# A change to a kernel

A Trainium2 kernel in Tile for eight cores. Each change is traced through the code before it is run; then its result is given, and at the end why.

## The inputs

From the reference program:

~~~python
kernel_name = 'mk_flamingo_gated_d1_seqx_r4_6d0349'
~~~

The reference program's inputs, by name, type and shape, before any split over the cores:

~~~text
x: bfloat16 [4, 512, 256]
ctx_1024: bfloat16 [4, 1024, 256]
g_xattn: bfloat16 [1]
g_ffn: bfloat16 [1]
L0_xattn_Wq: bfloat16 [256, 256]
L0_xattn_bq: bfloat16 [256]
L0_xattn_Wk: bfloat16 [256, 256]
L0_xattn_bk: bfloat16 [256]
L0_xattn_Wv: bfloat16 [256, 256]
L0_xattn_bv: bfloat16 [256]
L0_xattn_Wo: bfloat16 [256, 256]
L0_xattn_bo: bfloat16 [256]
L0_ffn_gate_w: bfloat16 [256, 8]
L0_ffn_gate_b: bfloat16 [8]
L0_ffn_sw1: bfloat16 [1, 256, 512]
L0_ffn_sb1: bfloat16 [1, 512]
L0_ffn_sw2: bfloat16 [1, 256, 256]
L0_ffn_sb2: bfloat16 [1, 256]
L0_ffn_rw1: bfloat16 [8, 256, 512]
L0_ffn_rb1: bfloat16 [8, 512]
L0_ffn_rw2: bfloat16 [8, 256, 256]
L0_ffn_rb2: bfloat16 [8, 256]
~~~

## The kernel

This version passes the check below.

~~~python
import numpy as np
import concourse.bass as bass
from concourse import mybir
from concourse.libnrt import (
    PhysicalAddress,
    get_dma_mask_from_physical,
    logical_to_physical_core_id,
)
BF = mybir.dt.bfloat16
FP = mybir.dt.float32
FR = mybir.dt.float32r
HF = mybir.dt.float16
AF = mybir.ActivationFunctionType
ALU = mybir.AluOpType
P = 128
NE = 9
def input_shard_spec():
    return {
        "x": (("core_a", "core_b"), "hbm", None),
        "ctx_1024": (("core_a", "core_b"), None, None),
    }
def kernel(tc, ins, outs):
    nc = tc.nc
    out = outs[0].rearrange("b s d -> (b s) d")
    with (
        tc.tile_pool(name="const", bufs=1) as cp,
        tc.tile_pool(name="work", bufs=2) as wp,
        tc.tile_pool(name="ptp", bufs=4) as ptp,
        tc.tile_pool(name="ps_o", bufs=1, space=bass.MemoryType.PSUM) as ps_o,
        tc.tile_pool(name="ps_w", bufs=3, space=bass.MemoryType.PSUM) as ps_w,
        tc.manual_schedule(),
    ):
        body(tc, nc, ins, out, cp, wp, ptp, ps_o, ps_w)
def body(tc, nc, ins, out, cp, wp, ptp, ps_o, ps_w):
    ps_s = None
    def bank(shape, dt=FP):
        return ps_w.tile(shape, dt, tag="w", name="w")
    def const(shape, dt, name):
        return cp.tile(shape, dt, name=name)
    row = lambda n: ins[n].rearrange("(a b) -> a b", a=1)
    half = lambda n: ins[n].rearrange("(c p) d -> p c d", p=P)
    x_sb = const([P, 2, 256], BF, "x_sb")
    ctx = const([P, 8, 256], BF, "ctx")
    wn = {n: const([P, 2, 256], BF, "wn_" + n) for n in ("Wk", "Wq", "Wv", "Wo")}
    xs = ins["x"][0].rearrange("(h p) d -> p h d", p=P)
    cs = ins["ctx_1024"][0].rearrange("(k p) d -> p k d", p=P)
    nc.sync.dma_start(out=x_sb[:, 0, :], in_=xs[:, 0, :])
    nc.scalar.dma_start(out=wn["Wk"][:], in_=half("L0_xattn_Wk"))
    nc.sync.dma_start(out=ctx[:, 0:2, :], in_=cs[:, 0:2, :])
    nc.scalar.dma_start(out=wn["Wq"][:], in_=half("L0_xattn_Wq"))
    nc.sync.dma_start(out=ctx[:, 2:4, :], in_=cs[:, 2:4, :])
    nc.sync.dma_start(out=ctx[:, 4:8, :], in_=cs[:, 4:8, :])
    nc.sync.dma_start(out=wn["Wv"][:], in_=half("L0_xattn_Wv"))
    nc.sync.dma_start(out=x_sb[:, 1, :], in_=xs[:, 1, :])
    nc.sync.dma_start(out=wn["Wo"][:], in_=half("L0_xattn_Wo"))
    nc.scalar.preload_act_table(AF.Exp)
    ident32 = const([P, P], FP, "ident32")
    ident = const([P, P], BF, "ident")
    identh = const([P, P], HF, "identh")
    hm8 = const([P, 8], FP, "hm8")
    hm = const([P, 4], FP, "hm")
    nc.gpsimd.memset(ident32[:], 1.0)
    nc.gpsimd.affine_select(out=ident32[:], in_=ident32[:], compare_op=ALU.is_equal, fill=0.0, base=0, pattern=[[-1, P]], channel_multiplier=1)
    idle = const([P, 512], BF, "idle")
    nc.vector.memset(idle[:], 0.0)
    brow = const([P, 3, 256], BF, "brow")
    nc.vector.memset(brow[:], 0.0)
    nc.gpsimd.dma_start(out=brow[0:1, 0, :], in_=row("L0_xattn_bq"))
    nc.gpsimd.dma_start(out=brow[0:1, 1, :], in_=row("L0_xattn_bv"))
    nc.gpsimd.memset(hm8[:], 1.0)
    nc.gpsimd.affine_select(out=hm8[:], in_=hm8[:], compare_op=ALU.is_ge, fill=0.0, base=0, pattern=[[-16, 8]], channel_multiplier=1)
    nc.gpsimd.affine_select(out=hm8[:], in_=hm8[:], compare_op=ALU.is_ge, fill=0.0, base=15, pattern=[[16, 8]], channel_multiplier=-1)
    nc.gpsimd.tensor_tensor(hm[:], hm8[:, 0:4], hm8[:, 4:8], op=ALU.add)
    mhalf = const([P, 1], FP, "mhalf")
    nc.vector.memset(mhalf[:], -0.5)
    ebase = const([P, 8], FP, "ebase")
    nc.vector.memset(ebase[:], float(np.e))
    nc.vector.tensor_copy(ident[:], ident32[:])
    nc.vector.tensor_copy(identh[:], ident32[:])
    V = const([P, 8, 16, 17], BF, "V")
    nc.vector.memset(V[:, :, :, 16:17], 1.0)
    b1_pad = const([P, 512], BF, "b1_pad")
    b2_pad = const([P, 256], BF, "b2_pad")
    nc.vector.memset(b1_pad[:], 0.0)
    nc.vector.memset(b2_pad[:], 0.0)
    one0 = lambda n: ident[:, 0:1].to_broadcast([P, n])
    gts = const([P, 2], BF, "gts")
    gateb = const([P, 8], BF, "gateb")
    gatew = const([P, 2, 8], BF, "gatew")
    w1 = const([P, 2, NE, 512], BF, "w1")
    w2 = const([P, 2, NE, 256], BF, "w2")
    nc.sync.dma_start(out=brow[0:1, 2, :], in_=row("L0_xattn_bo"))
    nc.sync.dma_start(out=gts[:, 0:1], in_=row("g_xattn").to_broadcast([P, 1]))
    nc.sync.dma_start(out=gts[:, 1:2], in_=row("g_ffn").to_broadcast([P, 1]))
    nc.sync.dma_start(out=gateb[:], in_=row("L0_ffn_gate_b").to_broadcast([P, 8]))
    nc.sync.dma_start(out=gatew[:], in_=ins["L0_ffn_gate_w"].rearrange("(c p) e -> p c e", p=P))
    nc.sync.dma_start(out=b1_pad[0:8, :], in_=ins["L0_ffn_rb1"][:, :])
    nc.sync.dma_start(out=b1_pad[8:9, :], in_=ins["L0_ffn_sb1"][:, :])
    nc.sync.dma_start(out=b2_pad[0:8, :], in_=ins["L0_ffn_rb2"][:, :])
    nc.sync.dma_start(out=b2_pad[8:9, :], in_=ins["L0_ffn_sb2"][:, :])
    for c in range(2):
        nc.sync.dma_start(out=w1[:, c, 8, :], in_=ins["L0_ffn_sw1"][0][c * P:(c + 1) * P, :])
    for c in range(2):
        nc.sync.dma_start(out=w1[:, c, 0:8, :], in_=ins["L0_ffn_rw1"][:, c * P:(c + 1) * P, :].rearrange("e p f -> p e f"))
    for c in range(2):
        nc.sync.dma_start(out=w2[:, c, 8, :], in_=ins["L0_ffn_sw2"][0][c * P:(c + 1) * P, :])
        nc.sync.dma_start(out=w2[:, c, 0:8, :], in_=ins["L0_ffn_rw2"][:, c * P:(c + 1) * P, :].rearrange("e p f -> p e f"))
    def norm_a(src):
        st = wp.tile([P, 6], FP, tag="st", name="st")
        mv = wp.tile([P, 2], FP, tag="mv", name="mv")
        ve = wp.tile([P, 1], FP, tag="ve", name="ve")
        rs = wp.tile([P, 1], FP, tag="rs", name="rs")
        nc.vector.bn_stats(st[:], src)
        nc.vector.bn_aggr(mv[:], st[:])
        nc.vector.tensor_scalar(ve[:], mv[:, 1:2], 1e-5, None, op0=ALU.add)
        nc.gpsimd.tensor_tensor(rs[:], ve[:], mhalf[:], op=ALU.pow)
        return mv, rs
    def norm_b(src, dst, mr):
        nc.vector.tensor_scalar(dst, src, mr[0][:, 0:1], mr[1][:], op0=ALU.subtract, op1=ALU.mult)
    wT = {n: const([P, 2, 256], BF, "wT_" + n) for n in ("Wk", "Wq", "Wv")}
    woR = const([P, 2, 256], FR, "woR")
    ctxT = const([P, 2, 1024], BF, "ctxT")
    KT = const([P, 2, 1024], BF, "KT")
    QX = const([P, 2, 2, 4, P], BF, "QX")
    xn = const([P, 2, 256], HF, "xn")
    xnT = const([P, 2, 2, P], HF, "xnT")
    def t_weight(n, copy, pt=None):
        pt = bank([P, 2, 256], BF) if pt is None else pt
        for o in range(2):
            for c in range(2):
                nc.tensor.transpose(pt[:, c, o * P:(o + 1) * P], wn[n][:, o, c * P:(c + 1) * P], ident[:])
        copy(wT[n][:] if n in wT else woR[:], pt[:])
    def t_ctx(k0, k1, copy, pt=None):
        n = (k1 - k0) * P
        pt = bank([P, 2, n], BF) if pt is None else pt
        for c in range(2):
            for k in range(k0, k1):
                nc.tensor.transpose(pt[:, c, (k - k0) * P:(k - k0 + 1) * P], ctx[:, k, c * P:(c + 1) * P], ident[:])
        copy(ctxT[:, :, k0 * P:k1 * P], pt[:])
    Nx = {}
    def t_x(h):
        Nx[h] = norm_a(x_sb[:, h, :])
    def t_x1(h):
        norm_b(x_sb[:, h, :], xn[:, h, :], Nx[h])
    def t_x2(h):
        pt = bank([P, 2, P], HF)
        for c in range(2):
            nc.tensor.transpose(pt[:, c, :], xn[:, h, c * P:(c + 1) * P], identh[:])
        nc.vector.tensor_copy(xnT[:, h, :, :], pt[:])
    def proj_k(m, k0, k1, copy):
        n = (k1 - k0) * P
        pk = bank([P, n])
        for c in range(2):
            nc.tensor.matmul(pk[:], lhsT=wT["Wk"][:, c, m * P:(m + 1) * P], rhs=ctxT[:, c, k0 * P:k1 * P], start=c == 0, stop=c == 1)
        copy(KT[:, m, k0 * P:k1 * P], pk[:])
    Qp = {}
    def proj_q(m, hv, key=0):
        pq = Qp[m, hv, key] = bank([P, P])
        nc.tensor.matmul(pq[:], lhsT=brow[:, 0, m * P:(m + 1) * P], rhs=one0(P), start=True, stop=False)
        for c in range(2):
            nc.tensor.matmul(pq[:], lhsT=wT["Wq"][:, c, m * P:(m + 1) * P], rhs=xnT[:, hv, c, :], start=False, stop=c == 1)
    def expand_q(m, hv, hs, key=0, act=False):
        for h in hs:
            if act:
                nc.scalar.activation(QX[:, m, hv, h, :], Qp[m, hv, key][:], AF.Copy, scale=hm[:, h:h + 1])
            else:
                nc.vector.tensor_scalar(QX[:, m, hv, h, :], Qp[m, hv, key][:], hm[:, h:h + 1], None, op0=ALU.mult)
    def proj_v(k2, copy):
        pv = bank([P, 2, 256])
        for i in range(2):
            kt = 2 * k2 + i
            for c in range(2):
                nc.tensor.matmul(pv[:, i, :], lhsT=ctxT[:, c, kt * P:(kt + 1) * P], rhs=wT["Wv"][:, c, :], start=c == 0, stop=c == 1)
        copy(
            V[:, 2 * k2:2 * k2 + 2, :, 0:16].rearrange("p a h d -> p (a h) d"),
            pv[:].rearrange("p a (h d) -> p (a h) d", d=16))
    def order(g):
        hv, r = divmod(g, 16)
        pair, r = divmod(r, 4)
        m, i = divmod(r, 2)
        return hv, m, 2 * pair + i
    Sb, Pb, Ob = {}, {}, {}
    def score(g):
        hv, m, kt = order(g)
        S = Sb[g] = ps_s.tile([P, 2, 4, P], FP, tag="S", name="S")
        for i in range(2):
            r = slice(64 * i, 64 * i + 64)
            nc.tensor.matmul(S[:, i, :, :], lhsT=KT[r, m, kt * P:(kt + 1) * P], rhs=QX[r, m, hv, :, :], start=True, stop=True, tile_position=(64 * i, 0))
    def expo(g):
        Pb[g] = ptp.tile([P, 8, P], BF, tag="pt", name="pt")
        nc.scalar.activation(Pb[g][:], Sb.pop(g)[:].rearrange("p a b q -> p (a b) q"), AF.Exp, scale=0.25)
    def pv(g):
        hv, m, kt = order(g)
        if g % 16 == 0:
            Ob[hv] = ps_o.tile([P, 16, 17], FP, tag="O", name="O")
        O, pt = Ob[hv], Pb.pop(g)
        for h in range(8):
            head = m * 8 + h
            nc.tensor.matmul(O[:, head, :], lhsT=pt[:, h, :], rhs=V[:, kt, head, :], start=g % 16 == 0 and h == 0, stop=kt == 7, skip_group_check=True)
    tg = const([P, 2], FP, "tg")
    D = [dict() for _ in range(2)]
    dv_copy = nc.vector.tensor_copy
    ac_copy = nc.scalar.copy
    b1c = const([P, 4, NE], FP, "b1c")
    hb1 = const([P, 2, NE], FP, "hb1")
    bvB = const([P, 2, P], FR, "bvB")
    def bias_cols():
        pb = bank([P, 4, NE])
        for f in range(4):
            nc.tensor.matmul(pb[:, f, :], lhsT=b1_pad[:, f * P:(f + 1) * P], rhs=ident[:, 0:NE], start=True, stop=True)
        nc.vector.tensor_copy(b1c[:], pb[:])
        nc.vector.tensor_scalar(hb1[:], pb[:, 0:2, :], 0.5, None, op0=ALU.mult)
        pv_ = bank([P, 2, P])
        for c in range(2):
            nc.tensor.matmul(pv_[:, c, :], lhsT=brow[:, 1, c * P:(c + 1) * P], rhs=one0(P), start=True, stop=True)
        nc.vector.tensor_copy(bvB[:], pv_[:])
    def out_a(hv):
        O = Ob[hv]
        rc = wp.tile([P, 16], FP, tag="rc", name="rc")
        nc.vector.reciprocal(rc[:], O[:, :, 16])
        at = D[hv]["at"] = wp.tile([P, 16, 16], FP, tag="at", name="at")
        nc.vector.tensor_tensor(at[:], O[:, :, 0:16], rc[:].unsqueeze(2).to_broadcast([P, 16, 16]), op=ALU.mult)
    def out_b(hv):
        pa = bank([P, 2, P])
        for c in range(2):
            nc.tensor.transpose(pa[:, c, :], D[hv]["at"][:, 8 * c:8 * c + 8, :].rearrange("p h d -> p (h d)"), ident32[:])
        aT = D[hv]["aT"] = wp.tile([P, 2, P], FR, tag="aT", name="aT")
        dv_copy(aT[:], pa[:])
    def out_c0(hv):
        po = D[hv]["po"] = bank([P, 256])
        nc.tensor.matmul(po[:], lhsT=one0(P), rhs=brow[:, 2, :], start=True, stop=False)
        for c in range(2):
            nc.tensor.matmul(po[:], lhsT=bvB[:, c, :], rhs=woR[:, c, :], start=False, stop=False)
    def out_c(hv):
        po = D[hv]["po"]
        for c in range(2):
            nc.tensor.matmul(po[:], lhsT=D[hv]["aT"][:, c, :], rhs=woR[:, c, :], start=False, stop=c == 1)
        x1 = D[hv]["x1"] = wp.tile([P, 256], FP, tag="x1", name="x1")
        nc.vector.scalar_tensor_tensor(x1[:], po[:], tg[:, 0:1], x_sb[:, hv, :], op0=ALU.mult, op1=ALU.add)
        D[hv]["mr"] = norm_a(x1[:])
    def out_c2(hv):
        xn2 = D[hv]["xn2"] = wp.tile([P, 256], HF, tag="xn2", name="xn2")
        norm_b(D[hv]["x1"][:], xn2[:], D[hv]["mr"])
    def out_d(hv):
        px = bank([P, 2, P], HF)
        for c in range(2):
            nc.tensor.transpose(px[:, c, :], D[hv]["xn2"][:, c * P:(c + 1) * P], identh[:])
        xT = D[hv]["xT"] = wp.tile([P, 2, P], HF, tag="xT", name="xT")
        dv_copy(xT[:], px[:])
    def gate_a(hv):
        xT = D[hv]["xT"]
        pg = bank([P, 8])
        for c in range(2):
            nc.tensor.matmul(pg[:], lhsT=xT[:, c, :], rhs=gatew[:, c, :], start=c == 0, stop=c == 1)
        lg = wp.tile([P, 8], FP, tag="lg", name="lg")
        nc.vector.tensor_tensor(lg[:], pg[:], gateb[:], op=ALU.add)
        m8 = wp.tile([P, 8], FP, tag="m8", name="m8")
        nc.vector.max(m8[:], lg[:])
        ld = wp.tile([P, 8], FP, tag="ld", name="ld")
        nc.vector.tensor_scalar(ld[:], lg[:], m8[:, 0:1], None, op0=ALU.subtract)
        ex = wp.tile([P, 8], FP, tag="ex", name="ex")
        nc.gpsimd.tensor_tensor(ex[:], ebase[:], ld[:], op=ALU.pow)
        mk = wp.tile([P, 8], FP, tag="mk", name="mk")
        nc.vector.tensor_scalar(mk[:], lg[:], m8[:, 1:2], None, op0=ALU.is_ge)
        D[hv].update(ex=ex, mk=mk)
    def gate_b(hv):
        ex, mk = D[hv]["ex"], D[hv]["mk"]
        sm = wp.tile([P, 1], FP, tag="sm", name="sm")
        nc.vector.tensor_reduce(sm[:], ex[:], axis=mybir.AxisListType.X, op=ALU.add)
        rm = wp.tile([P, 1], FP, tag="rm", name="rm")
        nc.vector.reciprocal(rm[:], sm[:])
        cw = cws[hv]
        nc.vector.scalar_tensor_tensor(cw[:, 0:8], ex[:], rm[:], mk[:], op0=ALU.mult, op1=ALU.mult)
    def gate_c(hv):
        cw = cws[hv]
        cwB = D[hv]["cwB"] = wp.tile([P, 8, P], BF, tag="cwB", name="cwB")
        for q in range(2):
            pb = bank([P, 4, P])
            for e in range(4):
                nc.tensor.matmul(pb[:, e, :], lhsT=cw[:, 4 * q + e:4 * q + e + 1].to_broadcast([P, P]), rhs=ident[:], start=True, stop=True)
            (ac_copy if hv else dv_copy)(cwB[:, 4 * q:4 * q + 4, :], pb[:])
        pw = bank([NE, P], BF)
        nc.tensor.transpose(pw[:], cw[:], ident[:])
        nc.vector.tensor_copy(cwT[hv][0:NE, :], pw[:])
    cws = [const([P, NE], BF, "cw%d" % i) for i in range(2)]
    cwT = [const([P, P], BF, "cwT%d" % i) for i in range(2)]
    H = [const([P, NE, 2, P], BF, "H%d" % i) for i in range(2)]
    yo = [const([P, 256], BF, "yo%d" % i) for i in range(2)]
    AB = {}
    def up(e, hv, ab=None):
        ab = AB[e, hv] = bank([P, 4, P]) if ab is None else ab
        for f in range(4):
            for c in range(2):
                nc.tensor.matmul(ab[:, f, :], lhsT=w1[:, c, e, f * P:(f + 1) * P], rhs=D[hv]["xT"][:, c, :], start=c == 0, stop=c == 1)
    def act(e, hv):
        act_1(e, hv)
        act_2(e, hv)
    def act_1(e, hv):
        ab = AB[e, hv]
        sg = wp.tile([P, 2, P], BF, tag="sg", name="sg")
        th = wp.tile([P, 2, P], BF, tag="th", name="th")
        for f in range(2):
            nc.scalar.activation(th[:, f, :], ab[:, f, :], AF.Tanh, bias=hb1[:, f, e:e + 1], scale=0.5)
        nc.gpsimd.tensor_scalar(sg[:], th[:], 0.5, 0.5, op0=ALU.mult, op1=ALU.add)
        if e < 8:
            cb = D[hv]["cwB"][:, e:e + 1, :].to_broadcast([P, 2, P])
            nc.vector.tensor_tensor(sg[:], sg[:], cb, op=ALU.mult)
        ss = D[hv]["ss", e] = wp.tile([P, 2, P], BF, tag="ss", name="ss")
        for f in range(2):
            nc.vector.scalar_tensor_tensor(ss[:, f, :], ab[:, f, :], b1c[:, f, e:e + 1], sg[:, f, :], op0=ALU.add, op1=ALU.mult)
    def act_2(e, hv):
        ab, ss = AB.pop((e, hv)), D[hv]["ss", e]
        for f in range(2):
            nc.vector.scalar_tensor_tensor(H[hv][:, e, f, :], ab[:, 2 + f, :], b1c[:, 2 + f, e:e + 1], ss[:, f, :], op0=ALU.add, op1=ALU.mult)
    def act_s(e, hv):
        ab = AB[e, hv]
        sg = D[hv]["sg", e] = wp.tile([P, 2, P], BF, tag="sgs", name="sg", bufs=4)
        for f in range(2):
            nc.scalar.activation(sg[:, f, :], ab[:, f, :], AF.Silu, bias=b1c[:, f, e:e + 1])
    def act_h(e, hv):
        ab, sg = AB.pop((e, hv)), D[hv]["sg", e]
        for f in range(2):
            nc.vector.scalar_tensor_tensor(H[hv][:, e, f, :], ab[:, 2 + f, :], b1c[:, 2 + f, e:e + 1], sg[:, f, :], op0=ALU.add, op1=ALU.mult)
    def act_w(e, hv, eng=None):
        cb = D[hv]["cwB"][:, e:e + 1, :].to_broadcast([P, 2, P])
        (eng or nc.vector).tensor_tensor(H[hv][:, e], H[hv][:, e], cb, op=ALU.mult)
    def down(hv, es, last=False):
        y = D[hv]["y"]
        for e in es:
            for f in range(2):
                nc.tensor.matmul(y[:], lhsT=H[hv][:, e, f, :], rhs=w2[:, f, e, :], start=False, stop=last and e == es[-1] and f == 1)
    def down_start(hv):
        y = D[hv]["y"] = ps_o.tile([P, 256], FP, tag="O", name="y") if hv == 0 else bank([P, 256])
        nc.tensor.matmul(y[:], lhsT=cwT[hv][:], rhs=b2_pad[:], start=True, stop=False)
    def finish(hv):
        nc.vector.scalar_tensor_tensor(yo[hv][:], D[hv]["y"][:], tg[:, 1:2], D[hv]["x1"][:], op0=ALU.mult, op1=ALU.add)
    ps_cm = tc.tile_pool(name="ps_s", bufs=2, space=bass.MemoryType.PSUM)
    ps_s = ps_cm.__enter__()
    junk = ps_o.tile([P, 512], FP, tag="O", name="junk")
    for _ in range(5):
        nc.tensor.matmul(junk[:], lhsT=idle[:, 0:P], rhs=idle[:], start=True, stop=True)
    pa = ps_s.tile([P, 2, 2, 512], BF, tag="S", name="pa")
    pb = ps_s.tile([P, 2, 2, 512], BF, tag="S", name="pb")
    sub = lambda t, i: t[:, i].rearrange("p a n -> p (a n)")[:, 0:512].rearrange("p (c n) -> p c n", c=2)
    t_x(0)
    t_weight("Wk", ac_copy, sub(pa, 0))
    t_x1(0)
    t_ctx(0, 2, dv_copy, sub(pb, 0))
    t_weight("Wq", ac_copy)
    t_x2(0)
    proj_k(0, 0, 2, ac_copy)
    proj_q(0, 0)
    proj_q(0, 0, 1)
    expand_q(0, 0, (0, 1))
    expand_q(0, 0, (2, 3), key=1, act=True)
    score(0)
    score(1)
    proj_q(1, 0)
    proj_k(1, 0, 2, dv_copy)
    expand_q(1, 0, range(4))
    t_weight("Wv", dv_copy)
    t_ctx(2, 4, dv_copy)
    recv = const([P, 2, 8, 256], BF, "recv")
    nc.gpsimd.memset(recv[:], 0.0)
    for hv in range(2):
        nc.gpsimd.memset(cwT[hv][:], 0.0)
        nc.gpsimd.memset(cws[hv][:, 8:9], 1.0)
    fill = {g: [] for g in range(33)}
    add = lambda g, f, *a, **k: fill[g].append(lambda: f(*a, **k))
    add(0, proj_v, 0, dv_copy)
    add(0, proj_k, 0, 2, 4, dv_copy)
    add(1, proj_k, 1, 2, 4, dv_copy)
    add(2, t_ctx, 4, 6, dv_copy)
    add(2, proj_v, 1, dv_copy)
    add(3, proj_k, 0, 4, 6, dv_copy)
    add(4, proj_k, 1, 4, 6, dv_copy)
    add(5, t_ctx, 6, 8, dv_copy)
    add(6, proj_v, 2, dv_copy)
    add(7, proj_k, 0, 6, 8, dv_copy)
    add(8, proj_k, 1, 6, 8, dv_copy)
    add(9, proj_v, 3, dv_copy)
    add(3, t_x, 1)
    add(5, t_x1, 1)
    add(6, t_x2, 1)
    add(9, proj_q, 0, 1)
    add(9, expand_q, 0, 1, range(4))
    add(11, proj_q, 1, 1)
    add(11, expand_q, 1, 1, range(4))
    add(12, lambda: nc.scalar.activation(tg[:], gts[:], AF.Tanh))
    add(12, t_weight, "Wo", dv_copy)
    add(14, bias_cols)
    add(16, out_a, 0)
    add(17, out_b, 0)
    add(16, out_c0, 0)
    add(18, out_c, 0)
    add(20, out_c2, 0)
    add(21, out_d, 0)
    add(22, gate_a, 0)
    add(24, gate_b, 0)
    add(25, gate_c, 0)
    for g, e in ((22, 8), (24, 0), (26, 1), (27, 2), (29, 3), (30, 4)):
        add(g, up, e, 0)
        add(g + (3 if e == 0 else 2), act_1, e, 0)
        if e != 4:
            add(g + (3 if e == 0 else 2), act_2, e, 0)
    for g in range(32):
        expo(g)
        if g + 2 < 32:
            score(g + 2)
        if g:
            pv(g - 1)
        for f in fill[g]:
            f()
    pv(31)
    out_c0(1)
    out_a(1)
    ps_cm.__exit__(None, None, None)
    with tc.tile_pool(name="ps_t", bufs=4, space=bass.MemoryType.PSUM, reuse_waits="tile") as ps_t:
        def up_w(e, hv):
            ab = AB[e, hv] = ps_t.tile([P, 4, P], FP, tag="t", name="t")
            up(e, hv, ab)
        up_w(5, 0)
        for f in fill[32]:
            f()
        nc.scalar.preload_act_table(AF.Silu)
        act_s(5, 0)
        out_b(1)
        act_2(4, 0)
        up_w(6, 0)
        act_s(6, 0)
        out_c(1)
        act_h(5, 0)
        up_w(7, 0)
        act_s(7, 0)
        out_c2(1)
        act_w(5, 0, nc.gpsimd)
        act_h(6, 0)
        down_start(0)
        down(0, [8, 0, 1, 2, 3])
        out_d(1)
        gate_a(1)
        act_w(6, 0, nc.gpsimd)
        act_h(7, 0)
        act_w(7, 0, nc.gpsimd)
        for e in (8, 0, 1):
            up_w(e, 1)
            act_s(e, 1)
            act_h(e, 1)
        gate_b(1)
        up_w(2, 1)
        act_s(2, 1)
        act_h(2, 1)
        up(3, 1)
        gate_c(1)
        act_s(3, 1)
        act_h(3, 1)
        down(0, [4, 5, 6, 7], True)
        act_w(0, 1)
        act_w(1, 1, nc.gpsimd)
        up_w(4, 1)
        act_s(4, 1)
        act_h(4, 1)
        act_w(2, 1)
        act_w(3, 1, nc.gpsimd)
        up_w(5, 1)
        act_s(5, 1)
        act_h(5, 1)
        act_w(4, 1, nc.gpsimd)
        finish(0)
        down_start(1)
        down(1, [8, 0])
        up_w(6, 1)
        act_s(6, 1)
        act_h(6, 1)
        act_w(5, 1)
        up_w(7, 1)
        act_s(7, 1)
        act_w(6, 1)
        act_h(7, 1)
        act_w(7, 1)
        down(1, [1, 2, 3, 4, 5, 6, 7], True)
        finish(1)
    groups = [list(range(8))]
    with tc.collective(replica_groups=groups, shared_outs=[recv[:]], sems=2) as cc:
        for arm in tc.SwitchCoreId([mybir.EngineType.Pool]):
            rank = arm.logical % 8
            base = arm.logical - rank
            root = logical_to_physical_core_id(base, arm.node_id_4)
            pa = PhysicalAddress.from_phys(root, node_id=arm.node_id_4)
            if not rank:
                cc.wait_entry_barrier(synchronizes=[recv[:]])
            for hv in range(2):
                if rank:
                    cc.remote_dma(
                        recv[:, hv, rank, :], yo[hv][:],
                        remote_sem=cc.sems[hv], pid=pa.pnc, routing_id=pa.rid,
                        dma_engine_mask=get_dma_mask_from_physical(int(arm) % 128, root))
                else:
                    total = sum(
                        bin(get_dma_mask_from_physical(logical_to_physical_core_id(base + r, arm.node_id_4), root)).count("1")
                        for r in range(1, 8))
                    cc.wait_inc(cc.sems[hv], total, acquire=[recv[:]])
    ov = out.rearrange("(r h p) d -> h p r d", r=8, h=2)
    for hv in range(2):
        nc.sync.dma_start(out=ov[hv][:, 0, :], in_=yo[hv][:])
        nc.sync.dma_start(out=ov[hv][:, 1:8, :], in_=recv[:, hv, 1:8, :])
~~~

## The check

Each version is built for the chip and then run in the instruction-level simulator with its race detector on. The run must end, and the outputs must be finite and agree with the reference within bounds. A version can fail by a data race, a semaphore race, a deadlock, NaN or inf, wrong values, a read of memory that it has not written, or a refusal by the build. The simulator fills memory that was never written with NaN and refuses most reads of bytes that still belong to an earlier tile. Tile gives a tile its slot at its first write; tiles of one tag take their slots in the order in which the code first writes them, while other ready work may be reordered; a deadlock over slots is found when the kernel is built.

## Change 1, to the kernel above

~~~diff
--- before.py
+++ after.py
@@ -63,7 +63,7 @@
     nc.gpsimd.affine_select(out=ident32[:], in_=ident32[:], compare_op=ALU.is_equal, fill=0.0, base=0, pattern=[[-1, P]], channel_multiplier=1)
     idle = const([P, 512], BF, "idle")
     nc.vector.memset(idle[:], 0.0)
-    brow = const([P, 3, 256], BF, "brow")
+    brow = const([P, 4, 256], BF, "brow")
     nc.vector.memset(brow[:], 0.0)
     nc.gpsimd.dma_start(out=brow[0:1, 0, :], in_=row("L0_xattn_bq"))
     nc.gpsimd.dma_start(out=brow[0:1, 1, :], in_=row("L0_xattn_bv"))
@@ -85,14 +85,13 @@
     nc.vector.memset(b2_pad[:], 0.0)
     one0 = lambda n: ident[:, 0:1].to_broadcast([P, n])
     gts = const([P, 2], BF, "gts")
-    gateb = const([P, 8], BF, "gateb")
     gatew = const([P, 2, 8], BF, "gatew")
     w1 = const([P, 2, NE, 512], BF, "w1")
     w2 = const([P, 2, NE, 256], BF, "w2")
     nc.sync.dma_start(out=brow[0:1, 2, :], in_=row("L0_xattn_bo"))
     nc.sync.dma_start(out=gts[:, 0:1], in_=row("g_xattn").to_broadcast([P, 1]))
     nc.sync.dma_start(out=gts[:, 1:2], in_=row("g_ffn").to_broadcast([P, 1]))
-    nc.sync.dma_start(out=gateb[:], in_=row("L0_ffn_gate_b").to_broadcast([P, 8]))
+    nc.sync.dma_start(out=brow[0:1, 3, 0:8], in_=row("L0_ffn_gate_b"))
     nc.sync.dma_start(out=gatew[:], in_=ins["L0_ffn_gate_w"].rearrange("(c p) e -> p c e", p=P))
     nc.sync.dma_start(out=b1_pad[0:8, :], in_=ins["L0_ffn_rb1"][:, :])
     nc.sync.dma_start(out=b1_pad[8:9, :], in_=ins["L0_ffn_sb1"][:, :])
@@ -220,8 +219,8 @@
         nc.vector.reciprocal(rc[:], O[:, :, 16])
         at = D[hv]["at"] = wp.tile([P, 16, 16], FP, tag="at", name="at")
         nc.vector.tensor_tensor(at[:], O[:, :, 0:16], rc[:].unsqueeze(2).to_broadcast([P, 16, 16]), op=ALU.mult)
-    def out_b(hv):
-        pa = bank([P, 2, P])
+    def out_b(hv, pa=None):
+        pa = bank([P, 2, P]) if pa is None else pa
         for c in range(2):
             nc.tensor.transpose(pa[:, c, :], D[hv]["at"][:, 8 * c:8 * c + 8, :].rearrange("p h d -> p (h d)"), ident32[:])
         aT = D[hv]["aT"] = wp.tile([P, 2, P], FR, tag="aT", name="aT")
@@ -249,11 +248,10 @@
         dv_copy(xT[:], px[:])
     def gate_a(hv):
         xT = D[hv]["xT"]
-        pg = bank([P, 8])
-        for c in range(2):
-            nc.tensor.matmul(pg[:], lhsT=xT[:, c, :], rhs=gatew[:, c, :], start=c == 0, stop=c == 1)
-        lg = wp.tile([P, 8], FP, tag="lg", name="lg")
-        nc.vector.tensor_tensor(lg[:], pg[:], gateb[:], op=ALU.add)
+        lg = bank([P, 8])
+        nc.tensor.matmul(lg[:], lhsT=one0(P), rhs=brow[:, 3, 0:8], start=True, stop=False)
+        for c in range(2):
+            nc.tensor.matmul(lg[:], lhsT=xT[:, c, :], rhs=gatew[:, c, :], start=False, stop=c == 1)
         m8 = wp.tile([P, 8], FP, tag="m8", name="m8")
         nc.vector.max(m8[:], lg[:])
         ld = wp.tile([P, 8], FP, tag="ld", name="ld")
@@ -278,7 +276,7 @@
             pb = bank([P, 4, P])
             for e in range(4):
                 nc.tensor.matmul(pb[:, e, :], lhsT=cw[:, 4 * q + e:4 * q + e + 1].to_broadcast([P, P]), rhs=ident[:], start=True, stop=True)
-            (ac_copy if hv else dv_copy)(cwB[:, 4 * q:4 * q + 4, :], pb[:])
+            (ac_copy if hv and q else dv_copy)(cwB[:, 4 * q:4 * q + 4, :], pb[:])
         pw = bank([NE, P], BF)
         nc.tensor.transpose(pw[:], cw[:], ident[:])
         nc.vector.tensor_copy(cwT[hv][0:NE, :], pw[:])
@@ -317,6 +315,13 @@
         sg = D[hv]["sg", e] = wp.tile([P, 2, P], BF, tag="sgs", name="sg", bufs=4)
         for f in range(2):
             nc.scalar.activation(sg[:, f, :], ab[:, f, :], AF.Silu, bias=b1c[:, f, e:e + 1])
+    def act_v(e, hv):
+        ab = AB.pop((e, hv))
+        sb = D[hv]["sb", e] = wp.tile([P, 2, P], BF, tag="sbs", name="sb", bufs=4)
+        for f in range(2):
+            nc.scalar.activation(sb[:, f, :], ab[:, 2 + f, :], AF.Identity, bias=b1c[:, 2 + f, e:e + 1])
+    def act_hv(e, hv):
+        nc.vector.tensor_tensor(H[hv][:, e], D[hv]["sb", e][:], D[hv]["sg", e][:], op=ALU.mult)
     def act_h(e, hv):
         ab, sg = AB.pop((e, hv)), D[hv]["sg", e]
         for f in range(2):
@@ -400,9 +405,8 @@
     add(25, gate_c, 0)
     for g, e in ((22, 8), (24, 0), (26, 1), (27, 2), (29, 3), (30, 4)):
         add(g, up, e, 0)
-        add(g + (3 if e == 0 else 2), act_1, e, 0)
-        if e != 4:
-            add(g + (3 if e == 0 else 2), act_2, e, 0)
+        if e not in (3, 4):
+            add(g + (3 if e == 0 else 2), act, e, 0)
     for g in range(32):
         expo(g)
         if g + 2 < 32:
@@ -414,65 +418,77 @@
     pv(31)
     out_c0(1)
     out_a(1)
+    act_1(3, 0)
     ps_cm.__exit__(None, None, None)
     with tc.tile_pool(name="ps_t", bufs=4, space=bass.MemoryType.PSUM, reuse_waits="tile") as ps_t:
         def up_w(e, hv):
             ab = AB[e, hv] = ps_t.tile([P, 4, P], FP, tag="t", name="t")
             up(e, hv, ab)
         up_w(5, 0)
-        for f in fill[32]:
-            f()
+        out_b(1, ps_t.tile([P, 2, P], FP, tag="t", name="pa"))
+        act_2(3, 0)
+        up_w(6, 0)
+        out_c(1)
+        act_1(4, 0)
         nc.scalar.preload_act_table(AF.Silu)
+        up_w(7, 0)
         act_s(5, 0)
-        out_b(1)
+        act_v(5, 0)
+        act_s(6, 0)
+        act_v(6, 0)
+        act_s(7, 0)
+        act_v(7, 0)
+        out_c2(1)
         act_2(4, 0)
-        up_w(6, 0)
-        act_s(6, 0)
-        out_c(1)
-        act_h(5, 0)
-        up_w(7, 0)
-        act_s(7, 0)
-        out_c2(1)
-        act_w(5, 0, nc.gpsimd)
-        act_h(6, 0)
         down_start(0)
-        down(0, [8, 0, 1, 2, 3])
+        down(0, [8, 0, 1, 2])
         out_d(1)
         gate_a(1)
+        act_hv(5, 0)
+        act_w(5, 0, nc.gpsimd)
+        act_hv(6, 0)
         act_w(6, 0, nc.gpsimd)
-        act_h(7, 0)
-        act_w(7, 0, nc.gpsimd)
-        for e in (8, 0, 1):
-            up_w(e, 1)
-            act_s(e, 1)
-            act_h(e, 1)
+        act_hv(7, 0)
+        act_w(7, 0)
+        up_w(8, 1)
+        act_s(8, 1)
+        act_h(8, 1)
+        up_w(0, 1)
+        act_s(0, 1)
+        act_v(0, 1)
+        act_hv(0, 1)
+        up_w(1, 1)
+        act_s(1, 1)
+        act_h(1, 1)
         gate_b(1)
         up_w(2, 1)
         act_s(2, 1)
-        act_h(2, 1)
+        act_v(2, 1)
+        act_hv(2, 1)
         up(3, 1)
         gate_c(1)
         act_s(3, 1)
         act_h(3, 1)
-        down(0, [4, 5, 6, 7], True)
-        act_w(0, 1)
+        down(0, [3, 4, 5, 6, 7], True)
+        act_w(0, 1, nc.gpsimd)
         act_w(1, 1, nc.gpsimd)
         up_w(4, 1)
         act_s(4, 1)
-        act_h(4, 1)
+        act_v(4, 1)
+        act_hv(4, 1)
         act_w(2, 1)
         act_w(3, 1, nc.gpsimd)
         up_w(5, 1)
         act_s(5, 1)
         act_h(5, 1)
-        act_w(4, 1, nc.gpsimd)
+        act_w(4, 1)
         finish(0)
         down_start(1)
         down(1, [8, 0])
         up_w(6, 1)
         act_s(6, 1)
         act_h(6, 1)
-        act_w(5, 1)
+        act_w(5, 1, nc.gpsimd)
         up_w(7, 1)
         act_s(7, 1)
         act_w(6, 1)
~~~

### Trace

1. Hunks in order.
 - `brow` grows from [P,3,256] to [P,4,256] BF. `gateb` goes, and its DMA becomes `brow[0:1, 3, 0:8]`.
 - `out_b` takes an optional PSUM tile.
 - `gate_a`: `lg` is now a `bank([P, 8])` holding bias plus product, with no SBUF copy.
 - `gate_c`: for hv=1 the q=0 copy moves to VectorE.
 - New `act_v` and `act_hv`, with new tag `sbs` (4 slots of 512 B).
 - Fill list: e=3 and e=4 lose their activations. e=8, 0, 1, 2 use `act`.
 - Tail: `act_1(3, 0)` precedes the `ps_s` exit, `fill[32]` is not run, ps_t order changes, expert 3 moves between the `down` calls, and several `act_w` calls change engine.

2. Who writes `brow[:, 3, 0:8]` before the matmul reads it? `nc.vector.memset(brow[:], 0.0)` covers all four rows of all partitions, and the DMA then writes partition 0, columns 0 to 7. The matmul has K=128 and `lhsT=one0(P)`, column 0 of the identity. Only partition 0 carries 1, so every output row gets the bias and zeros enter elsewhere. No unwritten byte is read. `gateb` appears nowhere else. Row growth is 512 B a partition.

3. Is the new accumulation group sound? Bias has `start=True, stop=False`; then c=0 and c=1 have `start=False`, the last with stop. `lg` is padded to its own bank, so the first matmul clears bits that no open group needs. The Trainium skill's PSUM page says such a first matmul clears the whole 2 KiB bank over the quadrants written, and all 128 partitions are written by all three matmuls. The BF bias pass followed by a pass pairing HF with BF has the pattern of `proj_q`. The sum is fp32 either way.

4. Are the new PSUM reads legal? `nc.vector.max(m8[:], lg[:])`, the `ld` subtract and the `mk` compare each take one tensor from PSUM, with scalars from SBUF. The PSUM page allows VectorE one PSUM tensor input per instruction and does not count pointer scalars. GpSimd's pow reads `ebase` and `ld`, both SBUF. `lg` is fp32 at a bank start.

5. Can the three `w` slots jam now that experts 3 and 4 are held longer? Run the end of the loop.
 - g=27: act 0 precedes up 2, so live tiles are up 1 and up 2.
 - g=28: act 1 frees up 1.
 - g=29: act 2 is appended before up 3, so only up 3 is live after it.
 - g=30: up 4 makes two live.
 - `out_c0(1)` takes the third slot as `po`.
 Now `out_b(1)` would be the fourth tile. It is given `ps_t.tile([P, 2, P], FP, tag="t", name="pa")`, so it asks no `w` slot. The next `w` tile is `px` in `out_d(1)`; by then `act_2(3, 0)`, `out_c(1)` and `act_2(4, 0)` have all been issued, freeing three slots. None of these depends on `px`.

6. Later `w` order is `px`, `lg`, `up(3, 1)`, `pb`, `pb`, `pw`, `y`. `up(3, 1)` holds one slot across `gate_c(1)`. `px` has been copied and `lg` has its last read at `mk`, so two slots carry `pb` q0 and q1. `pw` reuses a slot that one of the two `pb` copies frees. The VectorE q0 copy follows `act_hv(2, 1)`, whose inputs come from ACT instructions already issued. The q1 copy on ACT waits only for its PE pass, and `act_s(3, 1)` follows it. No circle forms.

7. Do the four `t` slots suffice? First writes: ab5, pa, ab6, ab7. pa is freed by the `aT` copy; ab5, ab6 and ab7 by their `act_v`. `up_w(8, 1)` is the fifth and comes after all of those. Then 8, 0, 1, 2 are each drained by `act_h` or `act_v` before `up_w(4, 1)`. A 1 KiB pa fits a 2 KiB slot, and ps_t's four banks replace the two-bank S slots, giving 1+3+4=8. Takeover from S waits on `expo(30)` and `expo(31)`, which need nothing from ps_t.

8. Does each engine's written order progress? VectorE: `out_a(1)`, ss3, aT copy, `act_2(3, 0)`, x1 and statistics, ss4, `out_c2`, `act_2(4, 0)`. ss3 needs GpSimd's sg3, which needs tanh3 on up 3 from g=29. PE: up 5, transposes, up 6, `out_c`, up 7, `down_start(0)`. `out_c` waits for aT, which precedes x1. GpSimd: sg3, pow, sg4. ACT: tanh3, tanh4, Silu preload, then 5, 6, 7. All edges point backwards in the text.

9. Does any activation land in the wrong table? Both Tanh pairs precede `preload_act_table(AF.Silu)`. Afterwards come Silu, Identity and Copy. The ScalarE page lists identity and copy among the fillers in every set, so `act_v` needs no switch.

10. Name and lifetime checks. `act_1` keeps AB and `act_2` pops it: 3 and 4 each pop once. `act_v` pops after `act_s` for (5,0), (6,0), (7,0), (0,1), (2,1), (4,1), and none of these calls `act_h`. `sbs` holds 5, 6, 7 at once, and all are consumed before (0,1) is written; `sgs` holds the same three, with (8,1) after their consumers. `ss`, `sg` and `th` have at most two live. `fill[32]` would have held only expert 4's `act_1`, now gone, so nothing is dropped.

11. Are all experts weighted and summed once? hv=0: 0 to 4 through `sg` times `cb`, 5 to 7 through `act_w`, and 8 unweighted. `down` runs [8,0,1,2] then [3,4,5,6,7] with the stop on the last. hv=1: `act_w` covers 0 to 7 once each, every one after its H write and after `gate_c(1)`. H[0][3] is written by `act_2(3, 0)` before the second `down`. The GpSimd and VectorE `act_w` calls touch separate H slices in SBUF.

12. Do values drift? `act_hv` computes (up+bias) times silu as before, with the first factor rounded to BF: about 2^-9 relative, the size of the roundings already on `sg` and H.

13. Forecast: the riskiest new access is expert 3's bank held past the loop while `po` takes the last `w` slot; the ps_t tile handed to `out_b(1)` closes it. Second is `nc.vector.max` reading PSUM, covered by the one-input rule. No fault was found, so a pass is expected.

Verdict before the run: it passes the check (chance of passing: 87 in 100).

### Result

The version passed the check.

## Why change 1 passed

A near version deadlocked:

~~~text
concourse.bass_interp.DeadlockException: Deadlock detected!
Tile w_1001 (needed by I-1002, InstMatmult from kernel.py::225) is waiting for a slot of tag 'w' (without tag= or offset=, a tile's tag is its name) of pool 'ps_w' (bufs=3); all of that tag's slots are held by w_925, w_944, w_971.
If the tiles on a line above must be live at the same time, raise bufs= for their tag or give some of them another tag.
Core 0, ins I-1003, InstMatmult from kernel.py::225 deadlocked waiting for instruction I-1002, InstMatmult from kernel.py::225 to start in instruction I-1003
[cut]
~~~

From that version to this one:

~~~diff
--- before.py
+++ after.py
@@ -220,6 +220,6 @@
         at = D[hv]["at"] = wp.tile([P, 16, 16], FP, tag="at", name="at")
         nc.vector.tensor_tensor(at[:], O[:, :, 0:16], rc[:].unsqueeze(2).to_broadcast([P, 16, 16]), op=ALU.mult)
-    def out_b(hv):
-        pa = bank([P, 2, P])
+    def out_b(hv, pa=None):
+        pa = bank([P, 2, P]) if pa is None else pa
         for c in range(2):
             nc.tensor.transpose(pa[:, c, :], D[hv]["at"][:, 8 * c:8 * c + 8, :].rearrange("p h d -> p (h d)"), ident32[:])
@@ -426,5 +426,5 @@
             up(e, hv, ab)
         up_w(5, 0)
-        out_b(1)
+        out_b(1, ps_t.tile([P, 2, P], FP, tag="t", name="pa"))
         act_2(3, 0)
         up_w(6, 0)
~~~

The easiest place to break is the PSUM tag `w`, which has three slots (`bufs=3`). This change takes expert 3's activations out of the loop; expert 4's already ran after it. After `out_c0(1)`, all three slots are therefore full: the up-projections of experts 3 and 4, and `po`.

Their last reads are in `act_2(3, 0)`, `act_2(4, 0)` and `out_c(1)`, all written after `out_b(1)`. The line that keeps this right is `out_b(1, ps_t.tile([P, 2, P], FP, tag="t", name="pa"))`, which takes its bank from the four `t` slots.

The near version called `out_b(1)` and so took a `bank`. Its message says `w_1001` waits for a slot of tag `w` held by `w_925`, `w_944`, `w_971`. Its `kernel.py::225` is, by the line numbers of the hunk above, the transpose in `out_b`, so `w_1001` is `pa`. The message does not name the code behind the holders; by the count above they are the two up-projections and `po`.

The circle is direct: `out_c(1)` reads the `aT` made from `pa`, and on VectorE `act_2(3, 0)` is written after the `aT` copy. Giving `pa` a `t` slot is the fix that the message suggests as another tag. The deciding rule is the message's: a tile cannot start while its tag's slots are all held.

The trace in hindsight. The forecast was right. Step 5 decided it: it ran the fills for g=27 to g=30, counted two live up-projections plus `po`, and named the `ps_t` tile as what spares a fourth `w` slot. Steps 7 and 8 added that the fifth `t` tile comes after the drains and that the written orders progress. The pass settles, for the simulator, the doubts over `nc.vector.max` reading PSUM, the bias group in `lg`, and the rounding of the `sb` factor. A run on a chip: not run.

To carry over. When a change delays the last reader of tiles in a small PSUM tag, count the slots still held at each later first write of that tag, and check that their releases do not come after work that needs the new tile.
